# A change to a kernel

A Trainium2 kernel in raw Bass. Each change is traced through the code before it is run; then its result is given, and at the end why.

## The inputs

From the reference program:

~~~python
kernel_name = 'mk_audio_tower_d1_tok_audfeat256_r4_6cf3d0'
~~~

The reference program's inputs, by name, type and shape:

~~~text
x: float32 [64, 375, 16]
L0_tok_W: float32 [64, 256]
L0_tok_b: float32 [64]
L0_tok_gamma: float32 [64]
L0_tok_beta: float32 [64]
L0_attn_Q: float32 [8, 64, 64]
L0_attn_E: float32 [8, 64, 64]
L0_ffn_router_w1: float32 [64, 32]
L0_ffn_router_b1: float32 [32]
L0_ffn_router_w2: float32 [32, 6]
L0_ffn_router_b2: float32 [6]
L0_ffn_expert_w1: float32 [6, 64, 64]
L0_ffn_expert_b1: float32 [6, 64]
L0_ffn_expert_w2: float32 [6, 64, 64]
L0_ffn_expert_b2: float32 [6, 64]
L0_ffn_expert_w3: float32 [6, 64, 64]
L0_ffn_expert_b3: float32 [6, 64]
~~~

## The kernel

This version passes the check below. Parts that the changes do not touch are left out, as marked.

~~~python
import concourse.bass as bass
from concourse import mybir
from contextlib import ExitStack
def audio_tower(nc, x, tok_w, tok_b, tok_gamma, tok_beta, attn_q, attn_e, router_w1, router_b1,
                router_w2, router_b2, w1, b1, w2, b2, w3, b3, out):
    F32, F32R = mybir.dt.float32, mybir.dt.float32r
    ALU, ACT, AX = mybir.AluOpType, mybir.ActivationFunctionType, mybir.AxisListType
    CLIPS, STEPS, FREQ = x.shape
    D, PATCH_IN = tok_w.shape
    HEADS = attn_q.shape[0]
    EXPERTS, _, HID = w1.shape
    RHID = router_w1.shape[1]
    T = out.shape[1]
    EPS = 1e-5
    BLK = PATCH_IN // 2
    NBLK = T + 1
    GC = 8
    GP = GC // 2
    G = CLIPS // GC
    N = GC * T
    ROWS = 64 + T
    BROWS = 64 + NBLK
    HP = HEADS // 2
    EP = EXPERTS // 2
# ... lines 25 to 28 left out
    with ExitStack() as ctx:
        def sb(name, shape, dt=F32):
            return ctx.enter_context(nc.sbuf_tensor(name, shape, dt))
        def pb(name):
            return ctx.enter_context(nc.psum_tensor(name, [128, 512], F32))
        def sem(name):
            return ctx.enter_context(nc.semaphore(name))
        ident = sb("ident", [128, 128])
# ... lines 37 to 43 stand in the diff
        w1_raw = sb("w1_raw", [128, EP, 128])
        w1_hi = sb("w1_hi", [128, EP, 128], F32R)
        w1_lo = sb("w1_lo", [128, EP, 128], F32R)
        rw1_raw = sb("rw1_raw", [128, RHID])
        rw1_hi = sb("rw1_hi", [128, RHID], F32R)
# ... lines 49 to 56 stand in the diff
        b1_sb = sb("b1_sb", [128, EP])
        b2_sb = sb("b2_sb", [128, EP])
# ... lines 59 to 62 left out
        spread_raw = sb("spread_raw", [128, GP * EP * 128])
        spread = sb("spread", [128, GP, EP, 128], F32R)
        tokb_sb = sb("tokb_sb", [128, D])
        gamma_sb = sb("gamma_sb", [128, D])
        beta_sb = sb("beta_sb", [128, D])
# ... lines 68 to 86 stand in the diff
        qs = sb("qs", [128, GC, HP, T])
# ... lines 88 to 95 stand in the diff
        logits = sb("logits", [128, GP, EXPERTS])
        logits_c = sb("logits_c", [128, GP, EXPERTS])
# ... lines 98 to 116 left out
        ring = [pb("ring0"), pb("ring1")]
        om = [pb("om0"), pb("om1")]
        zb = [pb("zb0"), pb("zb1")]
        tb = pb("tb")
        yb = pb("yb")
        def pairs_of(bank, width):
            return bank[:, :].rearrange("p (a c) -> p a c", a=GP)[:, :, 0:width]
# ... lines 124 to 129 stand in the diff
            sem(n) for n in ("tokw_loaded", "q_loaded", "e_loaded", "rows_loaded", "rest_loaded"))
        xin_cleared, cleared, consts = sem("xin_cleared"), sem("cleared"), sem("consts")
# ... lines 132 to 146 stand in the diff
        qs_copied = [sem(f"qs_copied{i}") for i in range(HP)]
        om_in_psum = [sem(f"om_in_psum{i}") for i in range(GP)]
# ... lines 149 to 157 stand in the diff
            sem(n) for n in ("rh_in_psum", "rh_made", "l_in_psum", "l_added", "l_max", "l_centred", "ex_made"))
        ex_summed, ex_inv, probs_made, ex2_made, above_made, tied_made, tied_cut, beats_made = (
            sem(n) for n in ("ex_summed", "ex_inv", "probs_made", "ex2_made", "above_made", "tied_made",
                             "tied_cut", "beats_made"))
        rank_made, picked_made, picked_sum, picked_inv, gate_made, gate_upper, gate_split = (
            sem(n) for n in ("rank_made", "picked_made", "picked_sum", "picked_inv", "gate_made",
# ... lines 164 to 171 left out
        gt_in_psum, gt_copied, o_in_psum, o_added = (
# ... lines 173 to 187 left out
        def since(g, first):
            return not isinstance(g, int) or g >= first
        @block.sync
        def _(sp):
# ... lines 192 to 200 left out
            for half in range(2):
                rows = slice(64 * half, 64 * half + D)
                sp.dma_start(rw1_raw[rows, :], router_w1).then_inc(q_loaded, 16)
                sp.dma_start(w1_raw[rows, :, :].rearrange("d p (s h) -> d (p s) h", s=2),
                             w1.rearrange("e d h -> d e h")).then_inc(q_loaded, 16)
            sp.dma_start(rb1_sb[:], router_b1.unsqueeze(1)).then_inc(rest_loaded, 16)
            sp.dma_start(rw2_sb[:], router_w2).then_inc(rest_loaded, 16)
            sp.dma_start(b1_sb[:], b1.rearrange("(p s) h -> (s h) p", s=2),
                         allow_slow_non_contiguous=True).then_inc(rest_loaded, 16)
# ... lines 210 to 216 stand in the diff
                             w2.rearrange("(p s) h f -> s h p f", s=2)[half]).then_inc(rest_loaded, 16)
            for p in range(GP):
                for top in (EXPERTS * p, EXPERTS * (GP + p)):
                    sp.dma_start(b3_raw[top:top + EXPERTS, p, :], b3).then_inc(rest_loaded, 16)
            def turn(g, project, attend, experts):
                ahead, now, last, before = counts(sp, g)
                if project and not (isinstance(g, int) and g == G - 2):
                    sp.wait_ge(x_in_psum, ahead)
                    load_blocks(g + 2)
                if experts:
# ... lines 227 to 233 stand in the diff
        @block.gpsimd
        def _(pool):
            eng = nc.gpsimd
            eng.memset(ident[:], 0.0).then_inc(pool_step, 1)
            pool.wait_ge(pool_step, 1)
# ... lines 239 to 248 stand in the diff
                              channel_multiplier=-1).then_inc(half_mask, 1)
            eng.affine_select(out=earlier[:], in_=earlier[:], compare_op=ALU.is_gt, fill=0.0, base=0,
# ... lines 251 to 257 stand in the diff
                done.then_inc(pool_step if part == 0 else spread_made, 1)
# ... lines 259 to 296 stand in the diff
            eng = nc.scalar
            act.dma_start(tokw_raw[:], tok_w).then_inc(tokw_loaded, 16)
            for dst, src in ((tokb_sb, tok_b), (gamma_sb, tok_gamma), (beta_sb, tok_beta), (rb2_sb, router_b2)):
                act.dma_start(dst[:], src.partition_broadcast(128)).then_inc(rows_loaded, 16)
            act.dma_start(e_raw[:].rearrange("i (h j) -> i h j", h=HEADS),
                          attn_e.rearrange("h i j -> i h j")).then_inc(e_loaded, 16)
            def turn(g, project, attend, experts):
                ahead, now, last, before = counts(act, g)
# ... lines 305 to 317 left out
                def h1_relu(e):
                    act.wait_ge(h1_in_psum[e], last)
                    if since(g, 2):
                        act.wait_ge(h2_in_psum[e], before)
                    eng.activation(h1[:, e, :], ring[e % 2][:, 0:N], ACT.Relu,
                                   bias=b1_sb[:, e:e + 1]).then_inc(h1_made[e], 1)
                def h2_relu(e):
                    act.wait_ge(h2_in_psum[e], last)
                    if since(g, 2):
# ... lines 327 to 332 stand in the diff
                    act.wait_ge(rh_in_psum, last)
                    if since(g, 2):
# ... lines 335 to 363 stand in the diff
                if attend:
                    z_copy(2)
# ... lines 366 to 382 stand in the diff
                    if not since(g, 0):
                        act.wait_ge(cleared, 10)
                    act.wait_ge(s_in_psum, ahead)
                    if since(g, 0):
                        act.wait_ge(qs_in_psum[HP - 1], now)
                        act.wait_ge(om_in_psum[GP - 1], now)
# ... lines 389 to 391 left out
                if attend:
                    act.wait_ge(a_in_psum, now)
                    if since(g, 1):
                        act.wait_ge(h1_in_psum[EP - 1], last)
                    eng.copy(h_split[0:64], clips_of(tb)[0:64]).then_inc(a_upper, 1)
            turns(act, turn)
        @block.vector
        def _(dve):
# ... lines 400 to 415 stand in the diff
                for k, (raw, hi, lo) in enumerate(((q_raw, q_hi, q_lo), (w1_raw, w1_hi, w1_lo),
                                                   (rw1_raw, rw1_hi, rw1_lo))):
                    dve.wait_ge(q_rounded, k + 1)
                    eng.tensor_tensor(lo[:], raw[:], hi[:].bitcast(F32), ALU.subtract).then_inc(q_split, 1)
                dve.wait_ge(spread_made, 1)
                eng.tensor_copy(spread[:].rearrange("p a e m -> p (a e m)"), spread_raw[:]).then_inc(spread_rounded, 1)
                dve.wait_ge(rest_loaded, 15 * 16)
                eng.tensor_copy(b3_hi[:], b3_raw[:]).then_inc(q_rounded, 1)
                dve.wait_ge(q_rounded, 4)
                eng.tensor_tensor(b3_lo[:], b3_raw[:], b3_hi[:].bitcast(F32), ALU.subtract).then_inc(q_split, 1)
            def row(v, n):
                return v.unsqueeze(1).to_broadcast([ROWS, GP, n])
            def wide(v, n):
                return v.unsqueeze(2).to_broadcast([ROWS, GP, n])
            def sum_rows(out_, in_, done):
                eng.tensor_reduce(out_, in_, axis=AX.X, op=ALU.add).then_inc(done, 1)
            def centre(out_, in_, sums, done):
# ... lines 433 to 440 stand in the diff
                        dve.wait_ge(z_in_psum[i], last)
                    eng.tensor_tensor(omega[0:ROWS, 2 * i:2 * i + 2, :, :].rearrange("p c h t -> p (c h t)"),
                                      om[i % 2][0:ROWS, 0:N], causal[0:ROWS, :], ALU.mult).then_inc(om_masked[i], 1)
                def weigh(e):
# ... lines 445 to 448 left out
                    eng.tensor_tensor(h2w[:, e, :, 0:T], clips_of(zb[e % 2]),
                                      h2[:, e, :].rearrange("p (c t) -> p c t", c=GC),
                                      ALU.mult).then_inc(h2_weighted[e], 1)
                if attend:
                    for i in (1, 3):
                        dve.wait_ge(qs_in_psum[i], now)
                        if i == 1 and since(g, 1):
# ... lines 456 to 495 stand in the diff
                    eng.tensor_tensor(probs[0:ROWS], ex[0:ROWS], wide(rst[0:ROWS, 2, :], EXPERTS),
                                      ALU.mult).then_inc(probs_made, 1)
                if attend:
                    mask(2)
# ... lines 500 to 508 left out
                if experts:
# ... lines 510 to 516 left out
                    eng.tensor_reduce(rank[0:ROWS], beats[0:ROWS], axis=AX.X, op=ALU.add).then_inc(rank_made, 1)
                    dve.wait_ge(rank_made, last)
                    dve.wait_ge(ex2_made, last)
                    eng.scalar_tensor_tensor(picked[0:ROWS], rank[0:ROWS], 1.5, ex2[0:ROWS], ALU.is_lt,
                                             ALU.mult).then_inc(picked_made, 1)
                    dve.wait_ge(picked_made, last)
# ... lines 523 to 535 stand in the diff
                    eng.tensor_tensor(gate[0:ROWS], picked[0:ROWS], wide(rst[0:ROWS, 4, :], EXPERTS),
                                      ALU.mult).then_inc(gate_made, 1)
                    dve.wait_ge(gate_made, last)
                    if since(g, 2):
                        dve.wait_ge(gt_in_psum, before)
                    eng.tensor_copy(gate_up[0:ROWS].bitcast(F32R), gate[0:ROWS]).then_inc(gate_upper, 1)
                    dve.wait_ge(gate_upper, last)
# ... lines 543 to 571 stand in the diff
                if project:
                    dve.wait_ge(s_ready, ahead)
                    if since(g, 0):
                        dve.wait_ge(z_in_psum[GP - 1], now)
                    for side in range(2):
# ... lines 577 to 584 left out
                    eng.tensor_tensor(s_split[64:128], clips_of(tb)[0:64], s_split[0:64].bitcast(F32),
                                      ALU.subtract).then_inc(s_split_made, 1)
                if attend:
                    dve.wait_ge(a_upper, now)
                    eng.tensor_tensor(h_split[64:128], clips_of(tb)[0:64], h_split[0:64].bitcast(F32),
                                      ALU.subtract).then_inc(a_split_made, 1)
# ... lines 591 to 597 stand in the diff
            mm, tr = nc.tensor.matmul, nc.tensor.transpose
            pe.wait_ge(consts, 1)
            pe.wait_ge(tokw_loaded, 16)
            for half in range(2):
                done = tr(yb[0:128, D * half:D * (half + 1)], tokw_raw[:, BLK * half:BLK * (half + 1)],
# ... lines 603 to 607 left out
            def turn(g, project, attend, experts):
                ahead, now, last, before = counts(pe, g)
# ... lines 610 to 618 left out
                def omega_product(i):
                    if i == 0:
                        pe.wait_ge(qs_copied[HP - 2], now)
                        pe.wait_ge(qs_copied[HP - 1], now)
                        pe.wait_ge(s_feat_made, now)
                    if i >= 2:
                        pe.wait_ge(om_masked[i - 2], now)
                    elif since(g, 1):
                        pe.wait_ge(om_masked[i + 2], last)
                    for c in range(2):
                        done = mm(om[i % 2][0:ROWS, HP * T * c:HP * T * (c + 1)], s_feat[:, 2 * i + c, 0:ROWS],
                                  qs[:, 2 * i + c, :, :].rearrange("p h t -> p (h t)"), start=True, stop=True)
                    done.then_inc(om_in_psum[i], 1)
                def z_product(i):
# ... lines 633 to 641 left out
                    for c in range(2):
                        done = mm(zb[i % 2][:, HP * T * c:HP * T * (c + 1)], s_tok[0:ROWS, 2 * i + c, :],
                                  omega[0:ROWS, 2 * i + c, :, :].rearrange("p h t -> p (h t)"), start=True, stop=True)
                    done.then_inc(z_in_psum[i], 1)
                def gate_spread(e):
                    if e == 0:
                        pe.wait_ge(gt_copied, last)
                    if e == 2:
                        pe.wait_ge(h2_weighted[0], last)
                    elif attend:
                        pe.wait_ge(z_copied[2 + e], now)
                    else:
                        pe.wait_ge(h2_weighted[2 - e], before)
                    for p in range(GP):
                        done = mm(zb[e % 2][:, 128 * p:128 * p + ROWS + 1], spread[:, p, e, :], gate_t[:, 0:ROWS + 1],
                                  start=True, stop=True)
                    done.then_inc(gate_in_psum[e], 1)
                def h1_product(e):
                    if e == 2:
                        pe.wait_ge(h1_made[0], last)
                    elif attend:
                        pe.wait_ge(qs_copied[2 + e], now)
                    elif e == 0:
                        pe.wait_ge(h2_made[EP - 1], before)
                    split_matmul(ring[e % 2][:, 0:N], w1_hi[:, e, :], w1_lo[:, e, :],
# ... lines 667 to 678 stand in the diff
                    pe.wait_ge(h2_weighted[e], last)
                    for p in range(GP):
                        done = mm(yb[0:ROWS, D * p:D * (p + 1)],
                                  h2w[:, e, 2 * p:2 * p + 2, :].rearrange("p c u -> p (c u)")[:, 0:ROWS],
                                  w3_sb[:, e, :], start=e == 0 and p == 0, stop=e == EP - 1,
                                  skip_group_check=True)
                    return done
                def h2_product(e):
                    pe.wait_ge(h1_made[e], last)
                    if e < 2:
                        pe.wait_ge(h1_made[e + 1], last)
                    else:
# ... lines 691 to 699 stand in the diff
                    qs_product(1)
                if experts:
                    pe.wait_ge(a_split_made, last)
                    split_matmul(tb[0:RHID, 0:N], rw1_hi[:], rw1_lo[:],
                                 h_split[:].rearrange("p c t -> p (c t)")).then_inc(rh_in_psum, 1)
# ... lines 705 to 747 stand in the diff
                if attend:
                    z_product(0)
                    omega_product(2)
                    z_product(1)
                    omega_product(3)
                    z_product(2)
                    head_sum(0)
                    z_product(3)
# ... lines 756 to 761 stand in the diff
                        pe.wait_ge(x_copied, ahead)
                    else:
# ... lines 764 to 781 stand in the diff
                if experts:
                    if attend:
                        pe.wait_ge(a_ready, now)
                    else:
                        pe.wait_ge(l_added, last)
# ... lines 787 to 792 left out
                if attend:
# ... lines 794 to 798 left out
                    for p in range(GP):
                        done = tr(tb[:, 128 * p:128 * p + ROWS], a_n[0:ROWS, p:p + 2, :].rearrange("p a d -> p (a d)"), ident[0:ROWS, 0:ROWS])
# ... lines 801 to 827 left out
~~~

## The check

Each version is built for the chip and then run in the instruction-level simulator with its race detector on. The run must end, and the outputs must be finite and agree with the reference within bounds. A version can fail by a data race, a semaphore race, a deadlock, NaN or inf, wrong values, a read of memory that it has not written, or a refusal by the build. The simulator fills memory that was never written with NaN and refuses most reads of bytes that still belong to an earlier tile.

## Change 1, to the kernel above

~~~diff
--- before.py
+++ after.py
@@ -37,7 +37,6 @@
         causal = sb("causal", [128, N])
         earlier = sb("earlier", [128, EXPERTS, EXPERTS])
         minus_half = sb("minus_half", [128, GP])
-        eps_sb = sb("eps_sb", [128, GP])
         q_raw = sb("q_raw", [128, HP, 128])
         q_hi = sb("q_hi", [128, HP, 128], F32R)
         q_lo = sb("q_lo", [128, HP, 128], F32R)
@@ -49,8 +48,11 @@
         rw1_lo = sb("rw1_lo", [128, RHID], F32R)
         e_raw = sb("e_raw", [D, HEADS * D])
         tokw_raw = sb("tokw_raw", [D, PATCH_IN])
-        e_t = sb("e_t", [128, HP, D])
+        e_t = sb("e_t", [128, HP, D + 1])
+        tokw_whole = sb("tokw_whole", [128, 2, D])
         tokw_t = sb("tokw_t", [128, 2, D])
+        tokb_c = sb("tokb_c", [128, D])
+        w_sums = sb("w_sums", [128, 3])
         w2_diag = sb("w2_diag", [128, EP, 128])
         w3_sb = sb("w3_sb", [128, EP, D])
         rw2_sb = sb("rw2_sb", [RHID, EXPERTS])
@@ -68,19 +70,18 @@
         rb2_sb = sb("rb2_sb", [128, EXPERTS])
         xin = sb("xin", [128, GP, BLK])
         x_t = sb("x_t", [128, GP, BROWS])
-        y = sb("y", [128, GP, D])
         y_c = sb("y_c", [128, GP, D])
-        y_sq = sb("y_sq", [128, GP, D])
+        y_sq = sb("y_sq", [128, GP, D + 1])
+        y_g = sb("y_g", [128, GP, D])
         y_n = sb("y_n", [128, GP, D])
-        y_g = sb("y_g", [128, GP, D])
-        hbuf = sb("hbuf", [128, G, GP, D])
+        hbuf = sb("hbuf", [128, G, GP, D + 1])
         h_c = sb("h_c", [128, GP, D])
-        h_sq = sb("h_sq", [128, GP, D])
-        h = sb("h", [128, GP, D])
+        h_sq = sb("h_sq", [128, GP, D + 1])
+        h = sb("h", [128, GP, D + 1])
         s = sb("s", [128, GP + 1, D])
-        st1 = sb("st1", [128, 4, GP])
-        st2 = sb("st2", [128, 4, GP])
-        st3 = sb("st3", [128, 4, GP])
+        st1 = sb("st1", [128, 2, GP])
+        st2 = sb("st2", [128, 2, GP])
+        st3 = sb("st3", [128, 2, GP])
         s_split = sb("s_split", [128, GC, T], F32R)
         s_feat = sb("s_feat", [128, GC, 128])
         s_tok = sb("s_tok", [128, GC, 128])
@@ -88,8 +89,8 @@
         omega = sb("omega", [128, GC, HP, T])
         z_t = sb("z_t", [128, HP, GP, 128])
         a_c = sb("a_c", [128, GP, D])
-        a_sq = sb("a_sq", [128, GP, D])
-        a = sb("a", [128, GP, D])
+        a_sq = sb("a_sq", [128, GP, D + 1])
+        a = sb("a", [128, GP, D + 1])
         a_n = sb("a_n", [128, GP + 1, D])
         h_split = sb("h_split", [128, GC, T], F32R)
         rh = sb("rh", [RHID, GC, 64])
@@ -124,6 +125,7 @@
         def clips_of(bank):
             return bank[:, :].rearrange("p (c u) -> p c u", u=64)[:, :, 0:T]
         y_ps = yb[:, 0:GP * D].rearrange("p (a d) -> p a d", a=GP)
+        r_ps = yb[:, 0:GP * (D + 1)].rearrange("p (a d) -> p a d", a=GP)
         l_ps = yb[:, 0:GP * EXPERTS].rearrange("p (a e) -> p a e", a=GP)
         x_loaded, stored = sem("x_loaded"), sem("stored")
         tokw_loaded, q_loaded, e_loaded, rows_loaded, rest_loaded = (
@@ -132,15 +134,13 @@
         half_mask, mask_made = sem("half_mask"), sem("mask_made")
         pool_step = sem("pool_step")
         e_in_psum, e_copied = sem("e_in_psum"), sem("e_copied")
-        w_in_psum, w_copied, q_rounded, q_split = (
-            sem(n) for n in ("w_in_psum", "w_copied", "q_rounded", "q_split"))
+        w_in_psum, w_copied, w_summed, w_centred, q_rounded, q_split = (
+            sem(n) for n in ("w_in_psum", "w_copied", "w_summed", "w_centred", "q_rounded", "q_split"))
         x_in_psum, x_copied, y_in_psum = sem("x_in_psum"), sem("x_copied"), sem("y_in_psum")
-        y_added, y_summed, y_centred, y_squared, y_var = (
-            sem(n) for n in ("y_added", "y_summed", "y_centred", "y_squared", "y_var"))
-        y_veps, y_rstd, y_normed, y_scaled, h_ready = (
-            sem(n) for n in ("y_veps", "y_rstd", "y_normed", "y_scaled", "h_ready"))
-        h_summed, h_centred, h_squared, h_var, h_veps, h_rstd, s_ready = (
-            sem(n) for n in ("h_summed", "h_centred", "h_squared", "h_var", "h_veps", "h_rstd", "s_ready"))
+        y_added, y_squared, y_var = sem("y_added"), sem("y_squared"), sem("y_var")
+        y_scaled, y_rstd, y_normed, h_ready = (sem(n) for n in ("y_scaled", "y_rstd", "y_normed", "h_ready"))
+        h_summed, h_centred, h_squared, h_var, h_rstd, s_ready = (
+            sem(n) for n in ("h_summed", "h_centred", "h_squared", "h_var", "h_rstd", "s_ready"))
         s_in_psum, s_upper, s_feat_top, s_feat_made, s_split_made, s_tok_made = (
             sem(n) for n in ("s_in_psum", "s_upper", "s_feat_top", "s_feat_made", "s_split_made", "s_tok_made"))
         qs_in_psum = [sem(f"qs_in_psum{i}") for i in range(HP)]
@@ -149,9 +149,8 @@
         om_masked = [sem(f"om_masked{i}") for i in range(GP)]
         z_in_psum = [sem(f"z_in_psum{i}") for i in range(GP)]
         z_copied = [sem(f"z_copied{i}") for i in range(GP)]
-        r_in_psum, a_ready, a_summed, a_centred, a_squared, a_var, a_veps, a_rstd, a_normed = (
-            sem(n) for n in ("r_in_psum", "a_ready", "a_summed", "a_centred", "a_squared", "a_var",
-                             "a_veps", "a_rstd", "a_normed"))
+        r_in_psum, a_ready, a_centred, a_squared, a_var, a_rstd, a_normed = (
+            sem(n) for n in ("r_in_psum", "a_ready", "a_centred", "a_squared", "a_var", "a_rstd", "a_normed"))
         h_kept, a_kept = sem("h_kept"), sem("a_kept")
         a_in_psum, a_upper, a_split_made = sem("a_in_psum"), sem("a_upper"), sem("a_split_made")
         rh_in_psum, rh_made, l_in_psum, l_added, l_max, l_centred, ex_made = (
@@ -210,7 +209,7 @@
             sp.dma_start(b2_sb[:], b2.rearrange("(p s) h -> (s h) p", s=2),
                          allow_slow_non_contiguous=True).then_inc(rest_loaded, 16)
             sp.dma_start(w3_sb[:], w3.rearrange("(p s) f o -> (s f) p o", s=2)).then_inc(rest_loaded, 16)
-            sp.wait_ge(cleared, 10)
+            sp.wait_ge(cleared, 13)
             for half in range(2):
                 rows = slice(64 * half, 64 * half + HID)
                 sp.dma_start(w2_diag[rows, :, rows],
@@ -227,7 +226,7 @@
                     sp.wait_ge(o_added, last)
                     for side in range(2):
                         sp.dma_start(out_rows[side][:, bass.ds(g * GP - GP, GP), :],
-                                     hbuf[64 * side:64 * side + T, bass.ds(g - 1, 1), :, :].rearrange(
+                                     hbuf[64 * side:64 * side + T, bass.ds(g - 1, 1), :, 0:D].rearrange(
                                          "p g a d -> p (g a) d")).then_inc(stored, 16)
             turns(sp, turn)
             sp.wait_ge(stored, 32 * G)
@@ -239,10 +238,9 @@
             eng.affine_select(out=ident[:], in_=ident[:], compare_op=ALU.not_equal, fill=1.0, base=0,
                               pattern=[[-1, 128]], channel_multiplier=1).then_inc(consts, 1)
             eng.memset(minus_half[:], -0.5).then_inc(pool_step, 1)
-            eng.memset(eps_sb[:], EPS).then_inc(pool_step, 1)
             eng.memset(earlier[:], 1.0).then_inc(pool_step, 1)
             eng.memset(causal[:], 1.0).then_inc(pool_step, 1)
-            pool.wait_ge(pool_step, 5)
+            pool.wait_ge(pool_step, 4)
             eng.affine_select(out=causal[0:64, :].rearrange("p (c t) -> p c t", c=GC),
                               in_=causal[0:64, :].rearrange("p (c t) -> p c t", c=GC),
                               compare_op=ALU.is_ge, fill=0.0, base=0, pattern=[[0, GC], [1, T]],
@@ -251,7 +249,7 @@
                               pattern=[[1, EXPERTS], [-1, EXPERTS]], channel_multiplier=0).then_inc(consts, 1)
             eng.memset(spread_raw[:], 0.0).then_inc(pool_step, 1)
             for part in range(2):
-                pool.wait_ge(pool_step, 6 + part)
+                pool.wait_ge(pool_step, 5 + part)
                 done = eng.affine_select(out=spread_raw[:], in_=spread_raw[:], compare_op=ALU.not_equal, fill=1.0,
                                          base=-GATES * part,
                                          pattern=[[-EXPERTS, GP], [-2, EP], [-1, 2], [0, HID]], channel_multiplier=1)
@@ -259,38 +257,41 @@
             eng.memset(s_tok[:], 0.0).then_inc(cleared, 1)
             eng.memset(z_t[:], 0.0).then_inc(cleared, 1)
             eng.memset(h2w[:], 0.0).then_inc(cleared, 1)
-            def rstd(st, var, veps, rstd_, value):
+            def rstd(st, var, rstd_, value):
                 pool.wait_ge(var, value)
-                eng.tensor_tensor(st[0:ROWS, 2, :], st[0:ROWS, 1, :], eps_sb[0:ROWS, :], ALU.add).then_inc(veps, 1)
-                pool.wait_ge(veps, value)
-                eng.tensor_tensor(st[0:ROWS, 3, :], st[0:ROWS, 2, :], minus_half[0:ROWS, :],
+                eng.tensor_tensor(st[0:ROWS, 1, :], st[0:ROWS, 0, :], minus_half[0:ROWS, :],
                                   ALU.pow).then_inc(rstd_, 1)
-                pool.wait_ge(rstd_, value)
             def wide(v):
                 return v.unsqueeze(2).to_broadcast([ROWS, GP, D])
             def row(v):
                 return v.unsqueeze(1).to_broadcast([ROWS, GP, D])
             pool.wait_ge(rows_loaded, 64)
-            pool.wait_ge(cleared, 10)
             def turn(g, project, attend, experts):
                 ahead, now, last, before = counts(pool, g)
-                if project:
-                    rstd(st1, y_var, y_veps, y_rstd, ahead)
-                    eng.tensor_tensor(y_n[0:ROWS], y_c[0:ROWS], wide(st1[0:ROWS, 3, :]),
+                if not since(g, 0):
+                    rstd(st1, y_var, y_rstd, 1)
+                    rstd(st2, h_var, h_rstd, 1)
+                elif project:
+                    pool.wait_ge(y_added, ahead)
+                    eng.tensor_tensor(y_g[0:ROWS], y_c[0:ROWS], row(gamma_sb[0:ROWS, :]),
+                                      ALU.mult).then_inc(y_scaled, 1)
+                    rstd(st1, y_var, y_rstd, ahead)
+                    pool.wait_ge(y_scaled, ahead)
+                    pool.wait_ge(y_rstd, ahead)
+                    eng.tensor_tensor(y_n[0:ROWS], y_g[0:ROWS], wide(st1[0:ROWS, 1, :]),
                                       ALU.mult).then_inc(y_normed, 1)
                     pool.wait_ge(y_normed, ahead)
-                    eng.tensor_tensor(y_g[0:ROWS], y_n[0:ROWS], row(gamma_sb[0:ROWS, :]),
-                                      ALU.mult).then_inc(y_scaled, 1)
-                    pool.wait_ge(y_scaled, ahead)
-                    eng.tensor_tensor(h[0:ROWS], y_g[0:ROWS], row(beta_sb[0:ROWS, :]), ALU.add).then_inc(h_ready, 1)
-                    rstd(st2, h_var, h_veps, h_rstd, ahead)
-                    if since(g, 0):
-                        pool.wait_ge(s_in_psum, now)
-                        pool.wait_ge(s_tok_made, now)
-                    eng.tensor_tensor(s[0:ROWS, 0:GP], h_c[0:ROWS], wide(st2[0:ROWS, 3, :]),
+                    pool.wait_ge(h_kept, now)
+                    eng.tensor_tensor(h[0:ROWS, :, 0:D], y_n[0:ROWS], row(beta_sb[0:ROWS, :]), ALU.add
+                                      ).then_inc(h_ready, 1)
+                    rstd(st2, h_var, h_rstd, ahead)
+                    pool.wait_ge(h_rstd, ahead)
+                    pool.wait_ge(s_in_psum, now)
+                    pool.wait_ge(s_tok_made, now)
+                    eng.tensor_tensor(s[0:ROWS, 0:GP], h_c[0:ROWS], wide(st2[0:ROWS, 1, :]),
                                       ALU.mult).then_inc(s_ready, 1)
                 if attend:
-                    rstd(st3, a_var, a_veps, a_rstd, now)
+                    rstd(st3, a_var, a_rstd, now)
             turns(pool, turn)
         @block.scalar
         def _(act):
@@ -327,6 +328,10 @@
                         act.wait_ge(h2_weighted[e], before)
                     eng.activation(h2[:, e, :], ring[(e + 1) % 2][:, 0:N], ACT.Relu,
                                    bias=b2_sb[:, e:e + 1]).then_inc(h2_made[e], 1)
+                def x_copy(value):
+                    act.wait_ge(x_in_psum, value)
+                    act.wait_ge(y_in_psum, value - 1 if isinstance(value, int) else now)
+                    eng.copy(x_t[:], pairs_of(tb, BROWS)).then_inc(x_copied, 1)
                 if attend:
                     qs_copy(0)
                 if experts:
@@ -335,29 +340,30 @@
                         act.wait_ge(l_in_psum, before)
                     if not since(g, 2):
                         act.wait_ge(rest_loaded, 15 * 16)
-                        act.wait_ge(cleared, 10)
                     eng.activation(rh[:, :, 0:T], tb[0:RHID, 0:N].rearrange("p (c t) -> p c t", c=GC),
                                    ACT.Relu, bias=rb1_sb[:, 0:1]).then_inc(rh_made, 1)
                 if attend:
                     qs_copy(2)
-                if project:
-                    act.wait_ge(x_in_psum, ahead)
-                    if since(g, 0):
-                        act.wait_ge(y_in_psum, now)
-                    eng.copy(x_t[:], pairs_of(tb, BROWS)).then_inc(x_copied, 1)
+                if project and since(g, 1):
+                    x_copy(ahead)
                 if experts:
                     h1_relu(0)
                     h1_relu(1)
+                if project:
+                    act.wait_ge(y_added, ahead)
+                    eng.activation(y_sq[0:ROWS, :, 0:D], y_c[0:ROWS], ACT.Square, scale=D ** -0.5
+                                   ).then_inc(y_squared, 1)
+                if not since(g, 0):
+                    x_copy(2)
+                if experts:
+                    h1_relu(2)
                     act.wait_ge(l_centred, last)
                     eng.activation(ex[0:ROWS], logits_c[0:ROWS], ACT.Exp).then_inc(ex_made, 1)
-                if project:
-                    act.wait_ge(y_centred, ahead)
-                    eng.activation(y_sq[0:ROWS], y_c[0:ROWS], ACT.Square, scale=D ** -0.5).then_inc(y_squared, 1)
-                if experts:
-                    h1_relu(2)
                 if attend:
                     z_copy(0)
                     z_copy(1)
+                elif experts:
+                    h2_relu(0)
                 if experts:
                     act.wait_ge(probs_made, last)
                     eng.activation(ex2[0:ROWS], probs[0:ROWS], ACT.Exp).then_inc(ex2_made, 1)
@@ -366,17 +372,21 @@
                     z_copy(3)
                 if project:
                     act.wait_ge(h_centred, ahead)
-                    eng.activation(h_sq[0:ROWS], h_c[0:ROWS], ACT.Square, scale=D ** -0.5).then_inc(h_squared, 1)
-                if experts:
+                    eng.activation(h_sq[0:ROWS, :, 0:D], h_c[0:ROWS], ACT.Square, scale=D ** -0.5).then_inc(h_squared, 1)
+                if experts:
+                    if not attend:
+                        h2_relu(1)
+                        h2_relu(2)
                     act.wait_ge(gt_in_psum, last)
                     if since(g, 2):
                         act.wait_ge(o_in_psum, before)
                     eng.copy(gate_t[:, 0:ROWS + 1], tb[:, 0:ROWS + 1]).then_inc(gt_copied, 1)
+                if experts and attend:
                     h2_relu(0)
                 if attend:
                     act.wait_ge(a_centred, now)
-                    eng.activation(a_sq[0:ROWS], a_c[0:ROWS], ACT.Square, scale=D ** -0.5).then_inc(a_squared, 1)
-                if experts:
+                    eng.activation(a_sq[0:ROWS, :, 0:D], a_c[0:ROWS], ACT.Square, scale=D ** -0.5).then_inc(a_squared, 1)
+                if experts and attend:
                     h2_relu(1)
                     h2_relu(2)
                 if project:
@@ -400,16 +410,32 @@
             eng = nc.vector
             eng.memset(xin[:], 0.0).then_inc(xin_cleared, 1)
             dve.wait_ge(w_in_psum, 1)
-            eng.tensor_copy(tokw_t[:], yb[:, 0:2 * D].rearrange("p (h i) -> p h i", h=2)).then_inc(w_copied, 1)
+            eng.tensor_copy(tokw_whole[:], yb[:, 0:2 * D].rearrange("p (h i) -> p h i", h=2)).then_inc(w_copied, 1)
+            dve.wait_ge(w_copied, 1)
+            eng.tensor_reduce(w_sums[:, 0:2], tokw_whole[:], axis=AX.X, op=ALU.add).then_inc(w_summed, 1)
+            dve.wait_ge(w_summed, 1)
+            eng.scalar_tensor_tensor(tokw_t[:], w_sums[:, 0:2].unsqueeze(2).to_broadcast([128, 2, D]), -1.0 / D,
+                                     tokw_whole[:], ALU.mult, ALU.add).then_inc(w_centred, 1)
+            dve.wait_ge(x_in_psum, 1)
+            eng.tensor_copy(x_t[:], pairs_of(tb, BROWS)).then_inc(x_copied, 1)
+            for tile in (y_sq, h_sq, a_sq):
+                eng.memset(tile[:], EPS).then_inc(cleared, 1)
+            dve.wait_ge(rows_loaded, 64)
+            eng.tensor_reduce(w_sums[:, 2:3], tokb_sb[:].unsqueeze(1), axis=AX.X, op=ALU.add).then_inc(w_summed, 1)
+            dve.wait_ge(w_summed, 2)
+            eng.scalar_tensor_tensor(tokb_c[:], w_sums[:, 2:3].to_broadcast([128, D]), -1.0 / D, tokb_sb[:],
+                                     ALU.mult, ALU.add).then_inc(w_centred, 1)
             for tile in (s_feat, rh, gate_parts, b3_raw, w2_diag, s, a_n):
                 eng.memset(tile[:], 0.0).then_inc(cleared, 1)
             dve.wait_ge(half_mask, 1)
             eng.tensor_copy(causal[64:128, :], causal[0:64, :]).then_inc(mask_made, 1)
-            dve.wait_ge(cleared, 10)
-            dve.wait_ge(rows_loaded, 64)
+            dve.wait_ge(cleared, 13)
+            dve.wait_ge(w_centred, 2)
             def split_weights():
                 dve.wait_ge(e_in_psum, 1)
-                eng.tensor_copy(e_t[:], ring[0][:, 0:HP * D].rearrange("p (h i) -> p h i", h=HP)).then_inc(e_copied, 1)
+                e_ps = ring[0][:, 0:HP * D].rearrange("p (h i) -> p h i", h=HP)
+                eng.tensor_copy(e_t[:, :, 0:D], e_ps).then_inc(e_copied, 1)
+                eng.tensor_reduce(e_t[:, :, D], e_ps, axis=AX.X, op=ALU.add).then_inc(e_copied, 1)
                 dve.wait_ge(q_loaded, 6 * 16)
                 for k, (raw, hi) in enumerate(((q_raw, q_hi), (w1_raw, w1_hi), (rw1_raw, rw1_hi))):
                     eng.tensor_copy(hi[:], raw[:]).then_inc(q_rounded, 1)
@@ -433,8 +459,8 @@
                 eng.scalar_tensor_tensor(out_, wide(sums, D), -1.0 / D, in_, ALU.mult, ALU.add).then_inc(done, 1)
             def turn(g, project, attend, experts):
                 ahead, now, last, before = counts(dve, g)
-                def h_of(k):
-                    return hbuf[0:ROWS, bass.ds(k, 1), :, :].rearrange("p g a d -> p (g a) d")
+                def h_of(k, width=D + 1):
+                    return hbuf[0:ROWS, bass.ds(k, 1), :, 0:width].rearrange("p g a d -> p (g a) d")
                 def mask(i):
                     dve.wait_ge(om_in_psum[i], now)
                     if since(g, 1):
@@ -456,40 +482,44 @@
                             dve.wait_ge(om_in_psum[GP - 1], last)
                         eng.tensor_copy(qs[:, :, i, :], ring[i % 2][:, 0:N].rearrange("p (c t) -> p c t", c=GC)
                                         ).then_inc(qs_copied[i], 1)
+                if project:
+                    dve.wait_ge(y_in_psum, ahead)
+                    if since(g, 0):
+                        dve.wait_ge(y_scaled, now)
+                    eng.tensor_tensor(y_c[0:ROWS], y_ps[0:ROWS], row(tokb_c[0:ROWS, :], D),
+                                      ALU.add).then_inc(y_added, 1)
+                if not since(g, 0):
+                    dve.wait_ge(y_added, 1)
+                    eng.tensor_tensor(y_g[0:ROWS], y_c[0:ROWS], row(gamma_sb[0:ROWS, :], D),
+                                      ALU.mult).then_inc(y_scaled, 1)
+                if attend:
+                    mask(0)
                 if experts:
                     dve.wait_ge(l_in_psum, last)
                     eng.tensor_tensor(logits[0:ROWS], l_ps[0:ROWS], row(rb2_sb[0:ROWS, :], EXPERTS),
                                       ALU.add).then_inc(l_added, 1)
-                if project:
-                    dve.wait_ge(y_in_psum, ahead)
-                    eng.tensor_tensor(y[0:ROWS], y_ps[0:ROWS], row(tokb_sb[0:ROWS, :], D),
-                                      ALU.add).then_inc(y_added, 1)
-                if experts:
                     dve.wait_ge(l_added, last)
                     eng.tensor_reduce(rst[0:ROWS, 0, :], logits[0:ROWS], axis=AX.X, op=ALU.max).then_inc(l_max, 1)
                 if project:
-                    dve.wait_ge(y_added, ahead)
-                    sum_rows(st1[0:ROWS, 0, :], y[0:ROWS], y_summed)
+                    dve.wait_ge(y_squared, ahead)
+                    sum_rows(st1[0:ROWS, 0, :], y_sq[0:ROWS], y_var)
                 if experts:
                     dve.wait_ge(l_max, last)
                     eng.tensor_tensor(logits_c[0:ROWS], logits[0:ROWS], wide(rst[0:ROWS, 0, :], EXPERTS),
                                       ALU.subtract).then_inc(l_centred, 1)
-                if project:
-                    dve.wait_ge(y_summed, ahead)
-                    centre(y_c[0:ROWS], y[0:ROWS], st1[0:ROWS, 0, :], y_centred)
-                if project:
-                    dve.wait_ge(y_squared, ahead)
-                    sum_rows(st1[0:ROWS, 1, :], y_sq[0:ROWS], y_var)
-                    if not since(g, 0):
-                        split_weights()
-                if attend:
-                    mask(0)
+                if not since(g, 0):
+                    split_weights()
+                    dve.wait_ge(y_rstd, 1)
+                    eng.tensor_tensor(y_n[0:ROWS], y_g[0:ROWS], wide(st1[0:ROWS, 1, :], D),
+                                      ALU.mult).then_inc(y_normed, 1)
+                    dve.wait_ge(y_normed, 1)
+                    eng.tensor_tensor(h[0:ROWS, :, 0:D], y_n[0:ROWS], row(beta_sb[0:ROWS, :], D),
+                                      ALU.add).then_inc(h_ready, 1)
+                if attend:
+                    mask(1)
                 if experts:
                     dve.wait_ge(ex_made, last)
                     sum_rows(rst[0:ROWS, 1, :], ex[0:ROWS], ex_summed)
-                if attend:
-                    mask(1)
-                if experts:
                     dve.wait_ge(ex_summed, last)
                     eng.reciprocal(rst[0:ROWS, 2, :], rst[0:ROWS, 1, :]).then_inc(ex_inv, 1)
                     dve.wait_ge(ex_inv, last)
@@ -523,13 +553,15 @@
                     sum_rows(rst[0:ROWS, 3, :], picked[0:ROWS], picked_sum)
                 if project:
                     dve.wait_ge(h_ready, ahead)
-                    sum_rows(st2[0:ROWS, 0, :], h[0:ROWS], h_summed)
+                    sum_rows(h[0:ROWS, :, D], h[0:ROWS, :, 0:D], h_summed)
                 if experts:
                     dve.wait_ge(picked_sum, last)
                     eng.reciprocal(rst[0:ROWS, 4, :], rst[0:ROWS, 3, :]).then_inc(picked_inv, 1)
                 if project:
                     dve.wait_ge(h_summed, ahead)
-                    centre(h_c[0:ROWS], h[0:ROWS], st2[0:ROWS, 0, :], h_centred)
+                    if since(g, 0):
+                        dve.wait_ge(s_ready, now)
+                    centre(h_c[0:ROWS], h[0:ROWS, :, 0:D], h[0:ROWS, :, D], h_centred)
                     eng.tensor_copy(h_of(g + 1), h[0:ROWS]).then_inc(h_kept, 1)
                 if experts:
                     dve.wait_ge(picked_inv, last)
@@ -543,29 +575,30 @@
                     eng.tensor_tensor(gate_low[0:ROWS], gate[0:ROWS], gate_up[0:ROWS], ALU.subtract).then_inc(gate_split, 1)
                 if project:
                     dve.wait_ge(h_squared, ahead)
-                    sum_rows(st2[0:ROWS, 1, :], h_sq[0:ROWS], h_var)
+                    sum_rows(st2[0:ROWS, 0, :], h_sq[0:ROWS], h_var)
+                if not since(g, 0):
+                    dve.wait_ge(h_rstd, 1)
+                    eng.tensor_tensor(s[0:ROWS, 0:GP], h_c[0:ROWS], wide(st2[0:ROWS, 1, :], D),
+                                      ALU.mult).then_inc(s_ready, 1)
                 if attend:
                     dve.wait_ge(r_in_psum, now)
                     dve.wait_ge(h_kept, now)
-                    eng.tensor_tensor(a[0:ROWS], y_ps[0:ROWS], h_of(g), ALU.add).then_inc(a_ready, 1)
+                    eng.tensor_tensor(a[0:ROWS], r_ps[0:ROWS], h_of(g), ALU.add).then_inc(a_ready, 1)
                     dve.wait_ge(a_ready, now)
-                    sum_rows(st3[0:ROWS, 0, :], a[0:ROWS], a_summed)
-                if attend:
-                    dve.wait_ge(a_summed, now)
-                    centre(a_c[0:ROWS], a[0:ROWS], st3[0:ROWS, 0, :], a_centred)
-                    eng.tensor_copy(h_of(g), a[0:ROWS]).then_inc(a_kept, 1)
+                    centre(a_c[0:ROWS], a[0:ROWS, :, 0:D], a[0:ROWS, :, D], a_centred)
+                    eng.tensor_copy(h_of(g, D), a[0:ROWS, :, 0:D]).then_inc(a_kept, 1)
                 if experts:
                     weigh(0)
                 if attend:
                     dve.wait_ge(a_squared, now)
-                    sum_rows(st3[0:ROWS, 1, :], a_sq[0:ROWS], a_var)
+                    sum_rows(st3[0:ROWS, 0, :], a_sq[0:ROWS], a_var)
                 if experts:
                     weigh(1)
                 if attend:
                     dve.wait_ge(a_rstd, now)
                     if since(g, 1):
                         dve.wait_ge(a_in_psum, last)
-                    eng.tensor_tensor(a_n[0:ROWS, 0:GP], a_c[0:ROWS], wide(st3[0:ROWS, 3, :], D),
+                    eng.tensor_tensor(a_n[0:ROWS, 0:GP], a_c[0:ROWS], wide(st3[0:ROWS, 1, :], D),
                                       ALU.mult).then_inc(a_normed, 1)
                 if experts:
                     weigh(2)
@@ -591,7 +624,7 @@
                 if experts:
                     dve.wait_ge(o_in_psum, last)
                     dve.wait_ge(a_kept, last)
-                    eng.tensor_tensor(h_of(g - 1), y_ps[0:ROWS], h_of(g - 1), ALU.add).then_inc(o_added, 1)
+                    eng.tensor_tensor(h_of(g - 1, D), y_ps[0:ROWS], h_of(g - 1, D), ALU.add).then_inc(o_added, 1)
             turns(dve, turn)
         @block.tensor
         def _(pe):
@@ -667,12 +700,12 @@
                                  h_split[:].rearrange("p c t -> p (c t)")).then_inc(h1_in_psum[e], 1)
                 def head_sum(p):
                     pe.wait_ge(z_copied[p], now)
-                    if p == 0 and project:
+                    if p == 0 and experts:
+                        pe.wait_ge(l_added, last)
+                    elif p == 0:
                         pe.wait_ge(y_added, ahead)
-                    elif p == 0 and experts:
-                        pe.wait_ge(l_added, last)
                     for i in range(HP):
-                        done = mm(yb[0:ROWS, D * p:D * (p + 1)], z_t[:, i, p, 0:ROWS], e_t[:, i, :],
+                        done = mm(yb[0:ROWS, (D + 1) * p:(D + 1) * (p + 1)], z_t[:, i, p, 0:ROWS], e_t[:, i, :],
                                   start=i == 0, stop=i == HP - 1)
                     return done
                 def last_layer(e):
@@ -691,9 +724,21 @@
                         pe.wait_ge(h2_made[0], last)
                     mm(ring[(e + 1) % 2][:, 0:N], w2_diag[:, e, :], h1[:, e, :], start=True,
                        stop=True).then_inc(h2_in_psum[e], 1)
+                def x_transposes(value):
+                    pe.wait_ge(x_loaded, 32 * value)
+                    for p in range(GP):
+                        done = tr(tb[:, 128 * p:128 * p + BROWS], xin[0:BROWS, p, :], ident[0:BROWS, 0:BROWS])
+                    done.then_inc(x_in_psum, 1)
+                def y_products(value):
+                    pe.wait_ge(x_copied, value)
+                    for p in range(GP):
+                        for half in range(2):
+                            done = mm(yb[0:ROWS, D * p:D * (p + 1)], x_t[:, p, half:half + ROWS],
+                                      tokw_t[:, half, :], start=half == 0, stop=half == 1)
+                    done.then_inc(y_in_psum, 1)
                 if attend:
                     if not since(g, 1):
-                        pe.wait_ge(e_copied, 1)
+                        pe.wait_ge(e_copied, 2)
                         pe.wait_ge(q_split, 4)
                         pe.wait_ge(spread_rounded, 1)
                     qs_product(0)
@@ -705,43 +750,42 @@
                 if attend:
                     qs_product(2)
                     qs_product(3)
-                if project:
-                    pe.wait_ge(x_loaded, 32 * ahead)
-                    if experts:
-                        pe.wait_ge(rh_made, last)
-                    elif attend:
-                        pe.wait_ge(s_split_made, now)
-                    for p in range(GP):
-                        done = tr(tb[:, 128 * p:128 * p + BROWS], xin[0:BROWS, p, :], ident[0:BROWS, 0:BROWS])
-                    done.then_inc(x_in_psum, 1)
+                if project and since(g, 1):
+                    pe.wait_ge(rh_made, last)
+                    x_transposes(ahead)
+                elif not since(g, 0):
+                    x_transposes(1)
                 if experts:
                     h1_product(0)
                     h1_product(1)
+                if project and since(g, 1):
+                    if since(g, 2):
+                        pe.wait_ge(o_added, before)
+                    y_products(ahead)
+                elif not since(g, 0):
+                    pe.wait_ge(w_centred, 1)
+                    y_products(1)
+                    pe.wait_ge(e_loaded, 16)
+                    for i in range(HP):
+                        done = tr(ring[0][:, D * i:D * (i + 1)], e_raw[:, 128 * i:128 * (i + 1)], ident[0:D, 0:D])
+                    done.then_inc(e_in_psum, 1)
+                    x_transposes(2)
+                    pe.wait_ge(y_added, 1)
+                    y_products(2)
+                if attend:
+                    omega_product(0)
+                if experts:
                     pe.wait_ge(rh_made, last)
-                    if since(g, 2):
+                    if project:
+                        pe.wait_ge(y_added, ahead)
+                    else:
                         pe.wait_ge(o_added, before)
                     for p in range(GP):
                         done = mm(yb[0:ROWS, EXPERTS * p:EXPERTS * (p + 1)],
                                   rh[:, 2 * p:2 * p + 2, :].rearrange("p c u -> p (c u)")[:, 0:ROWS], rw2_sb[:],
                                   start=True, stop=True)
                     done.then_inc(l_in_psum, 1)
-                if project:
-                    pe.wait_ge(w_copied, 1)
-                    pe.wait_ge(x_copied, ahead)
-                    if experts:
-                        pe.wait_ge(l_added, last)
-                    for p in range(GP):
-                        for half in range(2):
-                            done = mm(yb[0:ROWS, D * p:D * (p + 1)], x_t[:, p, half:half + ROWS],
-                                      tokw_t[:, half, :], start=half == 0, stop=half == 1)
-                    done.then_inc(y_in_psum, 1)
-                if not since(g, 0):
-                    pe.wait_ge(e_loaded, 16)
-                    for i in range(HP):
-                        done = tr(ring[0][:, D * i:D * (i + 1)], e_raw[:, 128 * i:128 * (i + 1)], ident[0:D, 0:D])
-                    done.then_inc(e_in_psum, 1)
-                if attend:
-                    omega_product(0)
+                if attend:
                     omega_product(1)
                 if experts:
                     h1_product(2)
@@ -756,6 +800,10 @@
                     head_sum(1)
                     head_sum(2)
                     head_sum(3).then_inc(r_in_psum, 1)
+                elif experts:
+                    h2_product(0)
+                    h2_product(1)
+                    h2_product(2)
                 if experts:
                     pe.wait_ge(gate_split, last)
                     if project:
@@ -764,18 +812,18 @@
                         pe.wait_ge(rh_made, last)
                     tr(tb[:, 0:ROWS + 1], gate_parts[0:ROWS + 1, :], ident[0:ROWS + 1, 0:ROWS + 1]
                        ).then_inc(gt_in_psum, 1)
-                    h2_product(0)
-                    gate_spread(0)
-                    h2_product(1)
-                    gate_spread(1)
-                    h2_product(2)
-                    gate_spread(2)
+                    for e in range(EP):
+                        if attend:
+                            h2_product(e)
+                        gate_spread(e)
                 if project:
                     pe.wait_ge(s_ready, ahead)
                     if experts:
                         pe.wait_ge(gt_copied, last)
+                    elif attend:
+                        pe.wait_ge(s_split_made, now)
                     else:
-                        pe.wait_ge(x_copied, ahead)
+                        pe.wait_ge(x_copied, 2)
                     for p in range(GP):
                         done = tr(tb[:, 128 * p:128 * p + ROWS], s[0:ROWS, p:p + 2, :].rearrange("p a d -> p (a d)"), ident[0:ROWS, 0:ROWS])
                     done.then_inc(s_in_psum, 1)
~~~

### Trace

1. The diff, hunk by hunk.
- Tiles: `eps_sb` and `y` go. `tokw_whole`, `tokb_c` and `w_sums` arrive. `e_t`, `y_sq`, `h_sq`, `a_sq`, `h`, `a` and `hbuf` gain a column D. `st1..st3` shrink to two rows.
- PSUM view `r_ps`: `yb` in strides of D+1.
- Semaphores: `w_summed` and `w_centred` added; the veps, `y_summed`, `y_centred` and `a_summed` ones dropped.
- SP: `cleared` wait 13; the store takes `0:D`.
- Pool: `pool_step` counts, `rstd`, LayerNorm order, a reduced turn -1.
- ACT: `x_copy`, the order of Square, Exp and relu, h2 order in the tail.
- DVE: centred weights in the prologue, first `x_t` copy, EPS memsets, `e_t` sum column, reordered turn.
- PE: `x_transposes`/`y_products`, two blocks in turn -1, logits after y, h2 before the gate in the tail.

2. Numbers. `p:p+2` over D fills 128 columns, so D=64, with GP=4, HP=4, EP=3. The visible waits fit ahead=g+2, now=g+1, last=g, before=g-1; turn -1 only projects.

3. Space and shapes. The tile changes roughly cancel apart from 16 bytes per g in `hbuf`. `r_ps` takes 4*65=260 fp32 of a 512-column bank. Each `head_sum` group starts and stops before the next; the Trainium skill's PSUM page says a start clears bits over the bank but not data, so finished groups survive.

4. Do all statistics mean the same? `tokw_t` is `tokw_whole` minus its mean over D per input row, and `tokb_c` is the centred bias, so `y_c` is already centred. Column D of the three square tiles holds EPS and ACT writes only `0:D`, with scale D**-0.5, so the sum over 65 columns is var+EPS. Row 0 of `st` feeds `pow` -0.5 into row 1, and every reader now uses index 1. For `a`, column D is the sum of h (carried in `hbuf`) plus the attention sum through the extra `e_t` column. Values agree.

5. Who writes each new column first? `h[..., D]` comes from `sum_rows(h[0:ROWS, :, D], ...)`, and `h_summed` is waited before the centring and the `hbuf` copy. `e_t[:, :, D]` raises `e_copied` to 2, and PE waits `e_copied, 2`. `hbuf` column D comes with `h_kept`, waited before `a`. All are written.

6. Counts. `pool_step`: ident 1, `minus_half` 2, `earlier` 3, `causal` 4, so wait 4; spread memset 5, part 0 gives 6, so waits 5 and 6. `cleared`: Pool 3, EPS 3, seven more memsets, 13. SP and DVE wait 13.

7. ACT still holds `act.wait_ge(cleared, 10)` in turn -1. Can ten be met by a changing mix of Pool and DVE increments? ACT earlier in that turn passed `act.wait_ge(y_added, ahead)`, and DVE issues that add only after `dve.wait_ge(cleared, 13)`. All 13 increments precede the wait, so it adds nothing and selects nothing. The removed ACT and Pool waits on 10 are covered by the same chain.

8. Prologue deadlock? DVE clears `xin`, waits `w_in_psum`, centres the weights, then waits `x_in_psum, 1`. PE raises that in `x_transposes(1)`, needing `x_loaded` 32. The SP lines that load block 0 are left out, but the turn code loads g+2, so turn -1 loads block 1 and block 0 must come earlier. DVE copies `x_t`, `x_copied` 1; PE has `w_centred` 1 and runs `y_products(1)`. DVE continues to `cleared` 13, freeing SP for `rest_loaded` and then block 1.

9. PE turn -1 continues: e transposes into `ring[0]`, `x_transposes(2)` on `x_loaded` 64. SP loads block 1 after `x_in_psum` 1, so `xin` is free; `tb` was read by the DVE copy and `x_copied` 1 was waited. `y_products(2)` waits `y_added, 1` (`yb` free) and `x_copied` 2. ACT performs Square on `y_added` 1, then `x_copy(2)`, which waits `x_in_psum` 2 and `y_in_psum` 1. No cycle: `split_weights` needs only `e_in_psum`, issued before the second block.

10. Mixed producers. `x_copied` is raised by DVE then ACT; ACT's raise needs `x_in_psum` 2, which PE issues after its wait on 1. `y_scaled`: DVE 1; Pool's 2 follows `y_added` 2, which follows DVE's `dve.wait_ge(y_scaled, now)`. `y_normed` and `h_ready`: Pool's second follows `y_var` 2, after DVE's waits on 1. `s_ready`: Pool waits `h_rstd` 2, which follows DVE's wait on `s_ready` 1, and also `s_in_psum` 1, after PE's wait. No increment can stand in for another.

11. Turn 0. PE does no x or y work, since turn -1 did block 1; ACT skips `x_copy` as well. DVE meets `y_in_psum` 2. `head_sum(0)` waits `y_added` 2 before overwriting `yb`. The s transposes wait `s_split_made` 1, freeing `tb`. SP passes `x_in_psum` 2 and loads block 2.

12. Turn 1: PE transposes block 2 on `x_loaded` 96 after `rh_made`; `yb` held r, read by `a_ready`. Is there a wait before `y_products(3)`, given that `o_added` is skipped? The rh product already waited `a_split_made, last`, downstream of `a`. From turn 2, `o_added, before` covers the expert output in `yb`. Then logits wait `y_added, ahead`, and `head_sum` waits `l_added`. The bank is handed on in order.

13. Cycle in a middle turn? PE: h1 0 and 1, y, omega 0, logits, omega 1, h1 2, z. DVE: y add, mask 0, logits, sum of `y_sq`, mask 1, Exp sum. ACT: h1 relu 0 and 1, `y_sq`, h1 relu 2, Exp, z copies. ACT's relu 2 needs PE past omega 1, which needs logits, which needs `y_added` and `rh_made`; none needs Exp. DVE's `y_squared` precedes relu 2 on ACT. It proceeds.

14. Buffer reuse by Pool. `y_c` is rewritten after `y_scaled` now, and after the previous `y_squared`. `h` is rewritten after `h_kept`; the centring read is covered too, since `y_var` follows DVE's `h_squared` wait. `h_c` is rewritten after `s_ready, now`. `st1` and `st2` variances are rewritten after `h_ready` and `s_ready`. The removed `pool.wait_ge(rstd_, value)` returns as explicit waits before y_n and s; for `st3` only DVE reads, behind `a_rstd`.

15. Tail turn without attention: h2 products use `ring` 1, 0, 1, guarded by `h1_made[1]`, `h1_made[2]`, `h2_made[0]`. ACT relus h2 0 before `probs_made`, then 1 and 2 before the gate copy. PE's gate transpose follows the h2 products, and `gate_split` on DVE needs `ex2_made`, which precedes h2 relu 1. No ring of waits.

16. Operand legality. The reduces write strided 2-D outputs on DVE; Pool touches only SBUF; no DVE operation takes two PSUM tensors. The store keeps a contiguous 64-element last dimension.

17. Weighing: the riskiest places are the stale `cleared, 10`, closed by ACT's prior `y_added` wait, and `y_products(3)` over `yb`, closed by `a_split_made, last`. No fault was found, so a pass is forecast, with some doubt over left-out waits.

Verdict before the run: it passes the check (chance of passing: 84 in 100).

### Result

The version passed the check.

## Why change 1 passed

A near version deadlocked:

~~~text
DeadlockException: Deadlock detected!
simulate(): machine quiescent with 9 timeline(s) still parked — deadlock:
  Core 0: ACT waits for PE, PE waits for ACT.
  The program has branches, so an instruction said to be still to come may never run.
  Core 0: ACT is stuck at I-561 (EventSemaphore, just before kernel.py:378): gt_in_psum (Sem221) is 7 and must be >= 8. PE I-1945 (Matmult, kernel.py:807) would add 1, but comes 2 instructions after I-1942, where PE is stuck.
  Core 0: PE is stuck at I-1942 (Matmult, kernel.py:719): h2_made0 (Sem215) is 7 and must be >= 8. ACT I-565 (Activation, kernel.py:329) would add 1, but comes 3 instructions after I-561, where ACT is stuck.
[cut]
~~~

From that version to this one:

~~~diff
--- before.py
+++ after.py
@@ -363,4 +363,6 @@
                     z_copy(0)
                     z_copy(1)
+                elif experts:
+                    h2_relu(0)
                 if experts:
                     act.wait_ge(probs_made, last)
@@ -373,13 +375,17 @@
                     eng.activation(h_sq[0:ROWS, :, 0:D], h_c[0:ROWS], ACT.Square, scale=D ** -0.5).then_inc(h_squared, 1)
                 if experts:
+                    if not attend:
+                        h2_relu(1)
+                        h2_relu(2)
                     act.wait_ge(gt_in_psum, last)
                     if since(g, 2):
                         act.wait_ge(o_in_psum, before)
                     eng.copy(gate_t[:, 0:ROWS + 1], tb[:, 0:ROWS + 1]).then_inc(gt_copied, 1)
+                if experts and attend:
                     h2_relu(0)
                 if attend:
                     act.wait_ge(a_centred, now)
                     eng.activation(a_sq[0:ROWS, :, 0:D], a_c[0:ROWS], ACT.Square, scale=D ** -0.5).then_inc(a_squared, 1)
-                if experts:
+                if experts and attend:
                     h2_relu(1)
                     h2_relu(2)
~~~

The easiest place to break is the last turn, which has `experts` but not `attend`. There PE now issues all of `h2_product(0)`, `h2_product(1)`, `h2_product(2)` before the gate transpose that raises `gt_in_psum`.

Products 0 and 2 both write `ring[(e + 1) % 2]`, that is `ring[1]`, so product 2 first waits `pe.wait_ge(h2_made[0], last)`. ACT must therefore finish `h2_relu(0)` before it waits for the transpose. `elif experts: h2_relu(0)` does that ahead of the `probs_made` wait, and `h2_relu(1)`, `h2_relu(2)` under `if not attend:` also come before `act.wait_ge(gt_in_psum, last)`.

The near version kept every h2 relu after that wait. Its message shows the ring: ACT held on `gt_in_psum` at 7 of 8; PE held on `h2_made0` at 7 of 8, two instructions before the matmult that would raise `gt_in_psum`. The value 8 fits the eighth expert group.

In attended turns PE issues the gate transpose before the h2 products, so ACT's later relus, now under `if experts and attend:`, are right there. The deciding rule comes from the code and the message: each engine's stream blocks at a wait, and its increment for the other stands behind it.

The trace in hindsight. The forecast was right. Step 15 decided it: it took ring banks 1, 0, 1, found product 2 guarded by `h2_made[0]`, and placed the relus before the gate copy. That is the ring that the near version closed. Step 17 ranked other places as riskiest and did not name this one.

No step's conclusion is found false. The clause of step 9 that `split_weights` "needs only `e_in_psum`" holds for PE's increments alone: it also waits `q_loaded`, `spread_made` and `rest_loaded`, which PE does not raise, so step 9's verdict stands. Step 2's turn counts and step 8's first block load rested on left-out lines; the pass settles both so far as this check goes. It also settles the doubts of step 7 on `cleared, 10` and of step 12 on `yb`, in the simulator only; the chip is not run.

To carry over. When one engine's work is moved ahead of a transpose in one kind of turn, check that the partner engine's matching drains move ahead of its wait for that transpose in the same turn, above all where two products share a PSUM bank.
